# A change to a kernel

A Trainium2 kernel in Tile for eight cores. Each change is traced through the code before it is run; then its result is given, and at the end why.

## The inputs

From the reference program:

~~~python
kernel_name = 'mk_pixart_seq_d1_seqx_r2_deb1ea'
~~~

The reference program's inputs, by name, type and shape, before any split over the cores:

~~~text
x: bfloat16 [16, 512, 512]
ctx_1024: bfloat16 [16, 120, 512]
cond_1024: bfloat16 [16, 512]
L0_xcond_Wq: bfloat16 [512, 512]
L0_xcond_bq: bfloat16 [512]
L0_xcond_Wkv: bfloat16 [512, 1024]
L0_xcond_bkv: bfloat16 [1024]
L0_xcond_Wp: bfloat16 [512, 512]
L0_xcond_bp: bfloat16 [512]
L0_xcond_Wss_q: bfloat16 [512, 1024]
L0_xcond_bss_q: bfloat16 [1024]
L0_xcond_Wss_kv: bfloat16 [512, 1024]
L0_xcond_bss_kv: bfloat16 [1024]
~~~

## The kernel

This version passes the check below.

~~~python
import math
from concourse import act_sets, mybir
from concourse.masks import make_identity
from concourse.replica_groups import get_cc_xor_peer_info
BF = mybir.dt.bfloat16
F32 = mybir.dt.float32
ET = mybir.EngineType
AF = mybir.ActivationFunctionType
OP = mybir.AluOpType
AX = mybir.AxisListType
I32 = mybir.dt.int32
LIMIT = 1e25
WARM = 18
P = 128
NB = 2
S = 120
GROUPS = [list(range(8))]
W8 = ("core_a", "core_b", "hbm")
TANH_SET = [s.name for s in act_sets.SETS].index("exp_and_others")
LNEXP_SET = [s.name for s in act_sets.SETS].index("natural_log_exp_and_others")
def input_shard_spec():
    return {
        "x": (W8, None, None),
        "ctx_1024": (W8, None, None),
        "L0_xcond_Wss_q": (None, W8),
        "L0_xcond_bss_q": (W8,),
        "L0_xcond_Wss_kv": (None, W8),
        "L0_xcond_bss_kv": (W8,),
    }
class Plan:
    def __init__(self, bufs):
        self.bufs = bufs
        self.tasks = {}
    def add(self, name, engs, fn, deps=(), at=0.0, slot=None, uses=(), due=None):
        assert name not in self.tasks, name
        self.tasks[name] = dict(engs=engs, fn=fn, deps=list(deps) + [n.split(".")[0] for n in uses], at=at, slot=slot, uses=list(uses), due=due)
    def after(self, name, *others):
        self.tasks[name]["deps"] += others
    def run(self, free):
        done = set()
        for item in ORDER.split():
            name, eng = item.split(":")
            task = self.tasks[name]
            assert eng in task["engs"] and done.issuperset(task["deps"]), item
            task["fn"](eng)
            done.add(name)
        assert len(done) == len(self.tasks), set(self.tasks) - done
ORDER = """
ct:p th:a lnset:a sct:v ss:p w0:p ssm:v w1:p pre:p w2:p bn00:v w3:p bnc0:a xch:g late:q w4:p w5:p w6:p bn01:v
w7:p w8:p w9:p rs00:a w10:p w11:p rsc0:a w12:p xn00:v w13:p rs01:a w14:p xnc0:v xt00:p bnc1:v ctp0:p modt:p
bias:p mod:v biasv:v w15:p cm0a:v w16:p cm0b:a w17:p xm0a:v xm0b:a xn01:v kp0:p bn11:v rsc1:a xt10:p ke0:a
qp00:p bn10:v xnc1:v rs1:a vp0:p qe00:v xm10:a xn11:v xn10:v ctp1:p ve0:v s0:p cm1:a xt20:p bn20:v qp10:p
bn21:v xb2:g e0:a xt21:p qe10:v vp1:p xb1:g xm21:v kp1:p bn31:v rs2:a xb4:g xm20:a ve1:v pd0:p s1:p ke1:v
xn20:g r0:a po0:p xn21:v qp20:p bn30:v e1:a ot0:v qp21:p xb7:g qe20:v xt31:p xb5:g qe21:v rs3:a po1:p xm31:v
pd1:p s2:p xb0:g xn30:v xt30:p e2:a y0:p xm30:v xn31:g qp31:p yt0:v r1:a s3:p qe31:v qp30:p xb3:g e3:a ot1:v
xt41:p xb6:g qe30:v pd2:p po2:p xm41:v xt40:p r2:a s4:p xm40:v y1:p e4:a ot2:v pd3:p yt1:v qp41:p r3:a y2:p
qe41:v s5:p yt2:v pd4:p e5:a po3:p qp40:p ot3:v y3:p qe40:v r4:a s6:p yt3:v po4:p e6:a ot4:v pd5:p y4:p r5:a
s7:p yt4:v po5:p e7:a pd6:p ot5:v y5:p r6:a po6:p yt5:v pd7:p h0:p r7:a ot6:v y6:p po7:p yt6:v h1:p ot7:v
fine:v total:p flag:v y71:p y70:p yt71:v yt70:v
"""
def kernel(tc, ins, outs):
    nc = tc.nc
    out = outs[0]
    x, ctx, cond = ins["x"], ins["ctx_1024"], ins["cond_1024"]
    Wq, bq = ins["L0_xcond_Wq"], ins["L0_xcond_bq"]
    Wkv, bkv = ins["L0_xcond_Wkv"], ins["L0_xcond_bkv"]
    Wp, bp = ins["L0_xcond_Wp"], ins["L0_xcond_bp"]
    Wsq, bsq = ins["L0_xcond_Wss_q"], ins["L0_xcond_bss_q"]
    Wsk, bsk = ins["L0_xcond_Wss_kv"], ins["L0_xcond_bss_kv"]
    isq = 1.0 / math.sqrt(32.0)
    def act_set(i):
        nc.scalar.add_instruction(mybir.InstLoadActFuncSet(name=nc.get_next_instruction_name(), act_func_set_id=i, ins=[], outs=[]))
    with (
        tc.sbuf_pool(name="w", bufs=1) as wp,
        tc.sbuf_pool(name="wk", bufs=3) as wk,
        tc.sbuf_pool(name="wf", bufs=1) as wf,
        tc.psum_pool(name="ps", bufs=2) as ps,
        tc.psum_pool(name="pso", bufs=1) as pso,
        tc.psum_pool(name="pss", bufs=1) as pss,
        tc.manual_schedule(engines={ET.PE, ET.DVE, ET.Activation, ET.Pool, ET.SP}),
    ):
        act_set(TANH_SET)
        idn = wp.tile([P, P], BF, name="idn")
        make_identity(nc, idn[:])
        eps = wp.tile([P, 1], F32, name="eps")
        nc.vector.memset(eps[:], 1e-5)
        heat = wp.tile([P, 512], BF, name="heat")
        nc.vector.memset(heat[:], 0.0)
        ones = wp.tile([S, 32], BF, name="ones")
        nc.vector.memset(ones[:], 1.0)
        ones_f = wp.tile([P, 16], F32, name="ones_f")
        nc.vector.memset(ones_f[:], 1.0)
        c_sb = wp.tile([16, 512], BF, name="c_sb")
        nc.sync.dma_start(out=c_sb[:], in_=cond[:, :])
        wss = wp.tile([P, 2, 4, P], BF, name="wss")
        nc.sync.dma_start(out=wss[:, 0, :, :], in_=Wsq.rearrange("(p k) f -> p k f", k=4))
        nc.sync.dma_start(out=wss[:, 1, :, :], in_=Wsk.rearrange("(p k) f -> p k f", k=4))
        x_sb = [[wp.tile([P, 2, 512], BF, name=f"x_sb{b}{h}") for h in range(2)] for b in range(NB)]
        def load_x(b, h):
            nc.sync.dma_start(out=x_sb[b][h][:], in_=x[b].rearrange("(p j) c -> p j c", j=4)[:, 2 * h:2 * h + 2, :])
        load_x(0, 0)
        bss = wp.tile([16, 256], BF, name="bss")
        nc.gpsimd.dma_start(out=bss[:, 0:128], in_=bsq[:].partition_broadcast(16))
        nc.gpsimd.dma_start(out=bss[:, 128:256], in_=bsk[:].partition_broadcast(16))
        ctx_sb = wp.tile([S, NB, 512], BF, name="ctx_sb")
        nc.sync.dma_start(out=ctx_sb[:], in_=ctx.rearrange("b s c -> s b c"))
        wkv = wp.tile([P, 4, 1024], BF, name="wkv")
        nc.sync.dma_start(out=wkv[:, :, 0:512], in_=Wkv.rearrange("(k p) f -> p k f", p=P)[:, :, 0:512])
        bqk = wp.tile([8, P], BF, name="bqk")
        nc.sync.dma_start(out=bqk[0:4, :], in_=bq.rearrange("(m p) -> m p", p=P))
        nc.sync.dma_start(out=bqk[4:8, :], in_=bkv[0:512].rearrange("(m p) -> m p", p=P))
        wq = wp.tile([P, 4, 512], BF, name="wq")
        bv_bc = wp.tile([S, 512], BF, name="bv_bc")
        wpj = wp.tile([P, 4, 512], BF, name="wpj")
        bp_bc = wp.tile([P, 512], BF, name="bp_bc")
        def late_loads(e):
            for k in range(2):
                nc.sync.dma_start(out=wq[:, 2 * k:2 * k + 2, :], in_=Wq.rearrange("(k p) f -> p k f", p=P)[:, 2 * k:2 * k + 2, :])
            load_x(0, 1)
            nc.sync.dma_start(out=wkv[:, :, 512:1024], in_=Wkv.rearrange("(k p) f -> p k f", p=P)[:, :, 512:1024])
            nc.sync.dma_start(out=bv_bc[:], in_=bkv[512:1024].partition_broadcast(S))
            load_x(1, 0)
            load_x(1, 1)
            for k in range(4):
                nc.sync.dma_start(out=wpj[:, k, :], in_=Wp.rearrange("(k p) f -> p k f", p=P)[:, k, :])
            nc.sync.dma_start(out=bp_bc[:], in_=bp[:].partition_broadcast(P))
        AT = dict(c=10.8, wss=11.7, x00=12.7, bss=12.6, ctx=13.4, wk=15.0, bqk=15.2, wq=17.0, x01=17.9, wv=19.5, bv=19.9, x10=20.7, x11=21.5, wp=23.1, bp=23.5)
        th = wp.tile([P, 4, 16], F32, name="th")
        sct = wp.tile([P, 4, 16], BF, name="sct")
        ssm = wp.tile([16, 256], BF, name="ssm")
        ssr = wp.tile([16, NB, P], BF, name="ssr")
        mod = wp.tile([P, NB, 16], F32, name="mod")
        bqk_sb = wp.tile([P, 8], F32, name="bqk_sb")
        ev = [wp.tile([P, 8, 512], BF, name=f"ev{u}") for u in range(8)]
        cn = wp.tile([S, NB, 512], BF, name="cn")
        cT = wp.tile([P, 4, NB, S], BF, name="cT")
        kT = wp.tile([P, 4, NB, S], BF, name="kT")
        v_sb = [wp.tile([S, 512], BF, name=f"v_sb{b}") for b in range(NB)]
        hT = [wp.tile([P, 4, 512], BF, name=f"hT{b}") for b in range(NB)]
        qT = [wp.tile([P, 4, 512], BF, name=f"qT{b}") for b in range(NB)]
        guard = wp.tile([P, 2, 8], F32, name="guard")
        nc.vector.memset(guard[:], 0.0)
        nmc = wp.tile([S, 1], F32, name="nmc")
        sqc = wp.tile([S, 1], F32, name="sqc")
        stc = wp.tile([S, 6], F32, name="stc")
        mvc = wp.tile([S, 2], F32, name="mvc")
        lvc = wp.tile([S, NB], F32, name="lvc")
        rsc = wp.tile([S, NB], F32, name="rsc")
        T = {}
        plan = Plan({"g": 2, "o": 1, "d": 1, "s": 1})
        add = plan.add
        def bank(tag, shape, dt, name):
            return (ps if tag == "g" else pso).tile(shape, dt, name=name, tag=tag)
        for w in range(WARM):
            def f(e, w=w):
                if w == 0:
                    T["heat"] = bank("d", [P, 512], F32, "heat_ps")
                nc.tensor.matmul(T["heat"][:, 0:256], lhsT=heat[:, 0:P], rhs=heat[:, 0:256], start=True, stop=True)
            add(f"w{w}", {"p": 0.132}, f, at=12.5, deps=[f"w{w - 1}"] if w else [], slot=None if w else "d", uses=["w0"] if w else [])
        def f(e):
            T["ct"] = bank("g", [P, 4, 16], BF, "ct_ps")
            for k in range(4):
                nc.tensor.transpose(T["ct"][:, k, :], c_sb[:].rearrange("b (p k) -> b k p", k=4)[:, k, :], idn[0:16, 0:16])
        add("ct", {"p": 0.07}, f, at=AT["c"], slot="g")
        def f(e):
            nc.scalar.activation(out=th[:], in_=T["ct"][:], func=AF.Tanh, scale=0.5)
            act_set(LNEXP_SET)
        add("th", {"a": 0.2}, f, uses=["ct"])
        add("sct", {"v": 0.14}, lambda e: nc.vector.scalar_tensor_tensor(out=sct[:], in0=th[:], scalar=1.0, in1=T["ct"][:], op0=OP.add, op1=OP.mult), deps=["th"], uses=["ct"])
        add("lnset", {"a": 1.3}, lambda e: None, deps=["th"])
        def f(e):
            T["ss"] = bank("g", [16, 2, P], F32, "ss_ps")
            for t in range(2):
                for k in range(4):
                    nc.tensor.matmul(T["ss"][:, t, :], lhsT=sct[:, k, :], rhs=wss[:, t, k, :], start=(k == 0), stop=(k == 3))
        add("ss", {"p": 0.53}, f, deps=["sct"], at=11.5, slot="g")
        def f(e):
            nc.vector.scalar_tensor_tensor(out=ssm[:], in0=T["ss"][:].rearrange("b t c -> b (t c)"), scalar=0.5, in1=bss[:], op0=OP.mult, op1=OP.add)
            nc.vector.tensor_copy(out=wq[0:16, 0, 0:2], in_=ssm[:, 0:2])
        add("ssm", {"v": 0.4}, f, uses=["ss"], at=AT["bss"])
        add("late", {"q": 1.0}, late_loads, deps=["ssm"])
        def f(e):
            with tc.collective(replica_groups=GROUPS, shared_outs=[ssr[:]], sems=1) as cc:
                n = cc.remote_dma_broadcast_einops(ssr[:], ssm[:], remote_sem=cc.sems[0], rearrange="R (S b) (t c) -> S (R t) b c", sizes={"t": 2, "b": 2})
                cc.wait_inc(cc.sems[0], n, acquire=[ssr[:]])
        add("xch", {"g": 2.55}, f, deps=["ssm"])
        def f(e):
            T["pre"] = pss.tile([P, 4, 1024], BF, name="pre", tag="sp")
            T["prea"] = bank("o", [P, 512], BF, "prea")
        add("pre", {"p": 0.0}, f, deps=["ss"], slot="s+o")
        def f(e):
            T["bias"] = T["pre"][:, 2, 64:72]
            nc.tensor.transpose(T["bias"], bqk[:], idn[0:8, 0:8])
        add("bias", {"p": 0.03}, f, at=AT["bqk"], deps=["pre"])
        add("biasv", {"v": 0.08}, lambda e: nc.vector.tensor_copy(out=bqk_sb[:], in_=T["bias"]), deps=["bias"], uses=["pre.s"])
        def f(e):
            T["mod"] = T["pre"][:, 2, 0:32].rearrange("p (b c) -> p b c", b=NB)
            for b in range(NB):
                nc.tensor.transpose(T["mod"][:, b, :], ssr[:, b, :], idn[0:16, 0:16])
        add("modt", {"p": 0.09}, f, deps=["xch", "pre"])
        def f(e):
            nc.vector.tensor_scalar(out=mod[:, :, 0:8], in0=T["mod"][:, :, 0:8], scalar1=1.0, scalar2=None, op0=OP.add)
            nc.vector.tensor_copy(out=mod[:, :, 8:16], in_=T["mod"][:, :, 8:16])
        add("mod", {"v": 0.17}, f, deps=["modt"], uses=["pre.s"])
        xn = [wp.tile([P, 2, 512], BF, name=f"xn{i}") for i in range(4)]
        srcs = {"c0": (ctx_sb[:, 0, :], S, cn[:, 0, :]), "c1": (ctx_sb[:, 1, :], S, cn[:, 1, :])}
        for i in range(4):
            for j in range(2):
                srcs[f"{i}{j}"] = (x_sb[i // 2][i % 2][:, j, :], P, xn[i][:, j, :])
        def moments(group, eng, members, at):
            mv = wp.tile([P, len(members), 2], F32, name=f"mv_{group}")
            lv = wp.tile([P, 2, len(members)], F32, name=f"lv_{group}")
            if any(srcs[m][1] < P for m in members):
                nc.vector.memset(mv[:], 1.0)
            for g, m in enumerate(members):
                src, n, dst = srcs[m]
                if eng == "v":
                    sm = wp.tile([P, 6], F32, name=f"sm_{m}")
                    def f(e, src=src, n=n, sm=sm, g=g):
                        nc.vector.bn_stats(out=sm[0:n, :], in_=src)
                        nc.vector.bn_aggr(out=mv[0:n, g, :], in_=sm[0:n, :])
                    add(f"bn{m}", {"v": 0.8}, f, at=at[g])
                else:
                    def f(e, src=src, n=n, g=g):
                        j1 = wk.tile([P, 512], BF, name="junk")
                        nc.scalar.activation(out=j1[0:n, :], in_=src, func=AF.Identity, scale=-1.0 / 512, accum_out=mv[0:n, g, 0:1])
                        j2 = wk.tile([P, 512], BF, name="junk")
                        nc.scalar.activation(out=j2[0:n, :], in_=src, func=AF.Square, bias=mv[0:n, g, 0:1], accum_out=mv[0:n, g, 1:2])
                    add(f"bn{m}", {"a": 1.35}, f, at=at[g], deps=["lnset"])
            def f(e):
                nc.scalar.activation(out=lv[:, 0, :], in_=mv[:, :, 1], func=AF.Ln, bias=eps[:], scale=1.0 if eng == "v" else 1.0 / 512)
                nc.scalar.activation(out=lv[:, 1, :], in_=lv[:, 0, :], func=AF.Exp, scale=-0.5)
            add(f"rs{group}", {"a": 0.45}, f, deps=[f"bn{m}" for m in members] + ["lnset"])
            for g, m in enumerate(members):
                src, n, dst = srcs[m]
                add(f"xn{m}", {"v": 0.33, "g": 2.04} if m[0] in "23" else {"v": 0.33}, lambda e, src=src, n=n, dst=dst, g=g: (nc.vector if e == "v" else nc.gpsimd).tensor_scalar(out=dst, in0=src, scalar1=mv[0:n, g, 0:1], scalar2=lv[0:n, 1, g:g + 1], op0=OP.subtract if eng == "v" else OP.add, op1=OP.mult), deps=[f"rs{group}"])
        moments("c0", "a", ["c0"], [AT["ctx"]])
        moments("00", "v", ["00"], [AT["x00"]])
        moments("01", "v", ["01"], [AT["x00"]])
        moments("c1", "v", ["c1"], [AT["ctx"]])
        for i in range(1, 4):
            moments(str(i), "v", [f"{i}0", f"{i}1"], [AT[f"x{i // 2}{i % 2}"]] * 2)
        def modulate(e, out_, in_, b, k, t):
            s_, b_ = mod[:, b, 2 * k + t:2 * k + t + 1], mod[:, b, 8 + 2 * k + t:8 + 2 * k + t + 1]
            if e == "a":
                nc.scalar.activation(out=out_, in_=in_, func=AF.Identity, scale=s_, bias=b_)
            else:
                nc.vector.tensor_scalar(out=out_, in0=in_, scalar1=s_, scalar2=b_, op0=OP.mult, op1=OP.add)
        def f(e):
            for kk in range(2):
                T["ctp0", kk] = (T["prea"][:, 0:256] if kk else T["pre"][:, 0, 0:256]).rearrange("p (k q) -> p k q", k=2)
                for k in range(2):
                    c = (2 * kk + k) * P
                    nc.tensor.transpose(T["ctp0", kk][:, k, 0:S], cn[:, 0, c:c + P], idn[0:S, 0:S])
        add("ctp0", {"p": 0.25}, f, deps=["xnc0", "pre"])
        for kk in range(2):
            def f(e, kk=kk):
                for k in range(2):
                    modulate(e, cT[:, 2 * kk + k, 0, :], T["ctp0", kk][:, k, 0:S], 0, 2 * kk + k, 1)
            add(f"cm0{'ab'[kk]}", {["v", "a"][kk]: [0.5, 0.68][kk]}, f, deps=["mod", "ctp0"], uses=["pre." + "so"[kk]])
        def f(e):
            T["ctp1"] = bank("g", [P, 4, P], BF, "ctp")
            for k in range(4):
                nc.tensor.transpose(T["ctp1"][:, k, 0:S], cn[:, 1, k * P:(k + 1) * P], idn[0:S, 0:S])
        add("ctp1", {"p": 0.25}, f, deps=["xnc1"], slot="g")
        def f(e):
            for k in range(4):
                modulate(e, cT[:, k, 1, :], T["ctp1"][:, k, 0:S], 1, k, 1)
        add("cm1", {"a": 1.36, "v": 1.0}, f, deps=["mod"], uses=["ctp1"])
        def f(e):
            for kk in range(2):
                T["xt0", kk] = (T["prea"][:, 256:512] if kk else T["pre"][:, 0, 256:512]).rearrange("p (k q) -> p k q", k=2)
                for k in range(2):
                    c = (2 * kk + k) * P
                    nc.tensor.transpose(T["xt0", kk][:, k, :], xn[0][:, 0, c:c + P], idn[:])
        add("xt00", {"p": 0.26}, f, deps=["xn00", "pre"])
        for kk in range(2):
            def f(e, kk=kk):
                for k in range(2):
                    modulate(e, hT[0][:, 2 * kk + k, 0:P], T["xt0", kk][:, k, :], 0, 2 * kk + k, 0)
            add(f"xm0{'ab'[kk]}", {["v", "a"][kk]: [0.5, 0.7][kk]}, f, deps=["mod", "xt00"], uses=["pre." + "so"[kk]])
        CHUNKS = [(0,), (1,), (2, 3), (4, 5), (6, 7)]
        for i, us in enumerate(CHUNKS):
            b, n = us[0] // 4, len(us)
            q0 = us[0] % 4 * P
            for kk in range(n if i else 0):
                tag = "od"[(i + kk) % 2] if i < 3 else "g"
                kn = 4 // n
                def f(e, i=i, us=us, kk=kk, tag=tag, n=n, kn=kn, b=b):
                    T["xt", i, kk] = bank(tag, [P, kn, n, P], BF, "xtp")
                    for j, u in enumerate(us):
                        for k in range(kn):
                            c = (kn * kk + k) * P
                            nc.tensor.transpose(T["xt", i, kk][:, k, j, :], xn[u // 2][:, u % 2, c:c + P], idn[:])
                add(f"xt{i}{kk}", {"p": 0.26}, f, deps=[f"xn{u // 2}{u % 2}" for u in us], slot=tag)
                def f(e, i=i, kk=kk, b=b, n=n, kn=kn, q0=q0):
                    for k in range(kn):
                        modulate(e, hT[b][:, kn * kk + k, q0:q0 + n * P], T["xt", i, kk][:, k, :, :].rearrange("p j q -> p (j q)"), b, kn * kk + k, 0)
                add(f"xm{i}{kk}", {"a": 0.91, "v": 0.64} if n == 2 else {"a": 1.4, "v": 1.0}, f, deps=["mod"], uses=[f"xt{i}{kk}"])
        def evac_bias(e, out_, in_, col):
            if e == "v":
                nc.vector.tensor_tensor(out=out_, in0=in_, in1=bqk_sb[:, col:col + in_.shape[1]].unsqueeze(2).to_broadcast([P, in_.shape[1], in_.shape[2]]), op=OP.add)
            else:
                for i in range(in_.shape[1]):
                    nc.scalar.activation(out=out_[:, i, :], in_=in_[:, i, :], func=AF.Identity, bias=bqk_sb[:, col + i:col + i + 1])
        for b in range(NB):
            def f(e, b=b):
                T["kp", b] = bank("g", [P, 4, S], F32, "kp")
                for m in range(4):
                    for k in range(4):
                        nc.tensor.matmul(T["kp", b][:, m, :], lhsT=wkv[:, k, m * P:(m + 1) * P], rhs=cT[:, k, b, :], start=(k == 0), stop=(k == 3))
            add(f"kp{b}", {"p": 1.0}, f, deps=["cm1"] if b else ["cm0a", "cm0b", f"w{WARM - 1}"], at=AT["wk"], slot="g")
            add(f"ke{b}", {"v": 0.57, "a": 0.98}, lambda e, b=b: evac_bias(e, kT[:, :, b, :], T["kp", b][:], 4), deps=["biasv"], uses=[f"kp{b}"])
        for b in range(NB):
            def f(e, b=b):
                T["vp", b] = bank("g", [S, 512], F32, "vp")
                for k in range(4):
                    nc.tensor.matmul(T["vp", b][:], lhsT=cT[:, k, b, :], rhs=wkv[:, k, 512:1024], start=(k == 0), stop=(k == 3))
            add(f"vp{b}", {"p": 1.05}, f, deps=["cm1"] if b else ["cm0a", "cm0b"], at=AT["wv"], slot="g")
            add(f"ve{b}", {"v": 0.6}, lambda e, b=b: nc.vector.tensor_tensor(out=v_sb[b][:], in0=T["vp", b][:], in1=bv_bc[:], op=OP.add), uses=[f"vp{b}"], at=AT["bv"])
        for i, us in enumerate(CHUNKS):
            b, n = us[0] // 4, len(us)
            q0 = us[0] % 4 * P
            for mm in range(n):
                mn = 4 // n
                def f(e, i=i, b=b, mm=mm, n=n, mn=mn, q0=q0):
                    T["qp", i, mm] = bank("g", [P, mn, n * P], F32, "qp")
                    for mi in range(mn):
                        m = mn * mm + mi
                        for k in range(4):
                            nc.tensor.matmul(T["qp", i, mm][:, mi, :], lhsT=wq[:, k, m * P:(m + 1) * P], rhs=hT[b][:, k, q0:q0 + n * P], start=(k == 0), stop=(k == 3))
                add(f"qp{i}{mm}", {"p": 1.08}, f, deps=[f"xm{i}{kk}" for kk in range(n)] if i else ["xm0a", "xm0b"], at=AT["wq"], slot="g")
                add(f"qe{i}{mm}", {"v": 0.6, "a": 0.72 if n == 2 else 0.98}, lambda e, i=i, b=b, mm=mm, n=n, mn=mn, q0=q0: evac_bias(e, qT[b][:, mn * mm:mn * mm + mn, q0:q0 + n * P], T["qp", i, mm][:], mn * mm), deps=["biasv"], uses=[f"qp{i}{mm}"])
        pr = {}
        for u in range(8):
            b = u // 4
            q0 = u % 4 * P
            i = [i for i, us in enumerate(CHUNKS) if u in us][0]
            def f(e, u=u, b=b, q0=q0):
                T["sp", u] = pss.tile([P, 4, 4, P], F32, name="sp", tag="sp")
                for m in range(4):
                    for j in range(4):
                        nc.tensor.matmul(T["sp", u][0:S, j, m, :], lhsT=kT[32 * j:32 * j + 32, m, b, :], rhs=qT[b][32 * j:32 * j + 32, m, q0:q0 + P], start=True, stop=True)
            add(f"s{u}", {"p": 0.26}, f, deps=[f"ke{b}"] + [f"qe{i}{mm}" for mm in range(len(CHUNKS[i]))], slot="s")
            def f(e, u=u):
                pr[u] = wk.tile([S, 4, 4, P], BF, name="pr")
                nc.scalar.activation(out=pr[u][:], in_=T["sp", u][0:S], func=AF.Exp, scale=isq, accum_out=guard[0:S, 1, u:u + 1])
            add(f"e{u}", {"a": 1.87}, f, uses=[f"s{u}"])
        xb, yt = {}, {}
        for u in range(8):
            b, j = u // 4, u % 4
            xb[u] = wp.tile([P, 512], F32, name=f"xb{u}")
            yt[u] = wp.tile([P, 512], BF, name=f"yt{u}")
            add(f"xb{u}", {"g": 1.11}, lambda e, u=u, b=b, j=j: nc.gpsimd.tensor_tensor(out=xb[u][:], in0=x_sb[b][j // 2][:, j % 2, :], in1=bp_bc[:], op=OP.add), at=AT["bp"], deps=["xch"])
            def f(e, u=u):
                if u < 7:
                    T["d", u] = bank("d", [P, 4, P], F32, "dp")[:]
                else:
                    last = pss.tile([P, 4, 4, P], F32, name="last", tag="sp")
                    T["d", u], T["o", u] = last[:, 0], last[:, 1]
                for m in range(4):
                    for j in range(4):
                        nc.tensor.matmul(T["d", u][32 * j:32 * j + 32, m, :], lhsT=ones[:], rhs=pr[u][:, j, m, :], start=True, stop=True)
            add(f"pd{u}", {"p": 0.27}, f, deps=[f"e{u}"], slot="d" if u < 7 else "s")
            def f(e, u=u, b=b):
                if u < 7:
                    T["o", u] = bank("o", [P, 4, P], F32, "op")[:]
                for m in range(4):
                    for j in range(4):
                        nc.tensor.matmul(T["o", u][32 * j:32 * j + 32, m, :], lhsT=v_sb[b][:, 128 * m + 32 * j:128 * m + 32 * j + 32], rhs=pr[u][:, j, m, :], start=True, stop=True)
            if u < 7:
                add(f"po{u}", {"p": 0.27}, f, deps=[f"e{u}", f"ve{b}"], slot="o")
            else:
                add(f"po{u}", {"p": 0.27}, f, deps=[f"e{u}", f"ve{b}"], uses=["pd7"])
            def f(e, u=u):
                T["ld", u] = wk.tile([P, 4, P], F32, name="ld")
                nc.scalar.activation(out=T["ld", u][:], in_=T["d", u], func=AF.Ln)
                T["rd", u] = wk.tile([P, 4, P], F32, name="rd")
                nc.scalar.activation(out=T["rd", u][:], in_=T["ld", u][:], func=AF.Exp, scale=-1.0, accum_out=guard[:, 0, u:u + 1])
            add(f"r{u}", {"a": 1.22}, f, uses=[f"pd{u}"])
            def f(e, u=u):
                T["oT", u] = wk.tile([P, 4, P], BF, name="oT")
                nc.vector.tensor_tensor(out=T["oT", u][:], in0=T["o", u], in1=T["rd", u][:], op=OP.mult)
            add(f"ot{u}", {"v": 0.6}, f, deps=[f"r{u}"] + ([] if u < 7 else ["po7"]), uses=[f"po{u}" if u < 7 else "pd7"])
            def f(e, u=u):
                if u < 6:
                    T["y", u] = bank("g", [P, 512], F32, "yp")
                for k in range(4):
                    nc.tensor.matmul(T["y", u][:], lhsT=T["oT", u][:, k, :], rhs=wpj[:, k, :], start=(k == 0), stop=(k == 3))
            if u < 7:
                add(f"y{u}", {"p": 1.05}, f, deps=[f"ot{u}"], at=AT["wp"], slot="g" if u < 6 else None, uses=[] if u < 6 else ["h0"])
            if u < 7:
                add(f"yt{u}", {"v": 0.6}, lambda e, u=u: nc.vector.tensor_tensor(out=yt[u][:], in0=T["y", u][:], in1=xb[u][:], op=OP.add), deps=[f"xb{u}", f"y{u}"], uses=[f"y{u}" if u < 6 else "h0"], due=3.0 * (7 - u))
        def warm(name, slot, n, after):
            def f(e):
                T[slot] = bank("g", [P, 512], F32, "yp")
                for i in range(n):
                    nc.tensor.matmul(T[slot][:], lhsT=heat[:, 0:P], rhs=heat[:], start=True, stop=True)
            add(name, {"p": 0.263 * n}, f, deps=[after], slot="g")
        warm("h0", ("y", 6), 2, "s7")
        warm("h1", ("y7", 0), 4, "po7")
        for hh in range(2):
            def f(e, hh=hh):
                if hh == 1:
                    T["y7", hh] = bank("g", [P, 512], F32, "yp")
                for k in range(4):
                    nc.tensor.matmul(T["y7", hh][:, 0:256], lhsT=T["oT", 7][:, k, :], rhs=wpj[:, k, 256 * hh:256 * hh + 256], start=(k == 0), stop=(k == 3))
            add(f"y7{hh}", {"p": 0.53}, f, deps=["ot7", "h1"], slot="g" if hh else None, uses=[] if hh else ["h1"])
            add(f"yt7{hh}", {"v": 0.34}, lambda e, hh=hh: nc.vector.tensor_tensor(out=yt[7][:, 256 * hh:256 * hh + 256], in0=T["y7", hh][:, 0:256], in1=xb[7][:, 256 * hh:256 * hh + 256], op=OP.add), deps=["xb7", f"y7{hh}"], uses=["y71" if hh else "h1"])
        fine = wp.tile([P, 16], F32, name="fine")
        count = wp.tile([P, 1], F32, name="count")
        flag = wp.tile([16, 16], BF, name="flag")
        flags = wp.tile([16, 8, 16], BF, name="flags")
        def f(e):
            nc.vector.tensor_scalar(out=fine[:], in0=guard[:].rearrange("p a u -> p (a u)"), scalar1=LIMIT, scalar2=None, op0=OP.is_lt)
            nc.vector.tensor_reduce(out=count[:], in_=fine[:], axis=AX.X, op=OP.add)
        add("fine", {"v": 0.25}, f, deps=[f"r{u}" for u in range(8)])
        def f(e):
            T["total"] = bank("d", [16, 16], F32, "total")
            nc.tensor.matmul(T["total"][:], lhsT=ones_f[:, 0:16], rhs=count[:].to_broadcast([P, 16]), start=True, stop=True)
        add("total", {"p": 0.06}, f, deps=["fine"], slot="d")
        add("flag", {"v": 0.1}, lambda e: nc.vector.tensor_scalar(out=flag[:], in0=T["total"][:], scalar1=P * 16 - 0.5, scalar2=None, op0=OP.is_lt), uses=["total"])
        plan.after("y70", "total")
        plan.after("yt70", "flag")
        plan.after("modt", "ctp0", "xt00")
        plan.after("xt00", "w14")
        plan.after("ctp0", "w14")
        plan.after("bias", "modt")
        plan.after("xn00", "ssm")
        plan.after("xn01", "xm0a")
        plan.after("bnc1", "xn00", "xnc0")
        plan.after("xm0a", "cm0a")
        plan.after("xm0b", "cm0b")
        plan.after("rsc1", "xm0b")
        plan.after("rs1", "xm0b")
        plan.after("bn10", "xm0a")
        plan.after("bn11", "xm0a")
        plan.after("ctp1", "modt")
        plan.after("xn01", "xn00", "xnc0")
        plan.run({"p": 8.6, "a": 10.3, "v": 8.9, "g": 11.0, "q": 12.0, "w": 0.0})
        PARTS = [(u, slice(0, 512)) for u in range(7)] + [(7, slice(0, 256)), (7, slice(256, 512))]
        def gather(cc, src, dst, lo, hi):
            for arm in tc.SwitchCoreId([ET.Pool, ET.SP], n=128):
                rank = arm.logical % 8
                if rank != 0:
                    info = get_cc_xor_peer_info(arm.logical, rank)
                    for sem, (u, cs) in list(zip(cc.sems, PARTS))[lo:hi]:
                        cc.remote_dma(dst[u][:, rank, cs], src[u][:, cs], remote_sem=sem, pid=info.peer_pid, routing_id=info.peer_routing_id, dma_engine_mask=info.peer_dma_mask)
                else:
                    if lo == 0:
                        cc.wait_entry_barrier(synchronizes=[])
                    tot = sum(get_cc_xor_peer_info(arm.logical, r).peer_dma_mask.bit_count() for r in range(1, 8))
                    for sem, (u, cs) in list(zip(cc.sems, PARTS))[lo:hi]:
                        b, j = u // 4, u % 4
                        ov = out.rearrange("(r b) (p j) c -> b j p r c", b=2, j=4)[b, j]
                        if u < 7:
                            nc.sync.dma_start(out=ov[:, 0, :], in_=src[u][:, :])
                        cc.wait_inc(sem, tot, acquire=[dst[u][:, :, cs]])
                        nc.sync.dma_start(out=ov[:, 1:8, cs], in_=dst[u][:, 1:8, cs])
                    if hi == len(PARTS):
                        nc.sync.dma_start(out=ov[:, 0, :], in_=src[7][:, :])
        with tc.collective(replica_groups=GROUPS, shared_outs=[e[:] for e in ev] + [flags[:]], sems=10) as cc:
            gather(cc, yt, ev, 0, 7)
            n = cc.remote_dma_broadcast_einops(flags[:], flag[:], remote_sem=cc.sems[9], repeat="R p f -> S p R f")
            gather(cc, yt, ev, 7, 9)
            cc.wait_inc(cc.sems[9], n, acquire=[flags[:]])
        worst = wp.tile([1, 1], I32, name="worst")
        nc.vector.tensor_reduce(out=worst[:], in_=flags[0:1, :, 0], axis=AX.X, op=OP.max)
        redo = nc.values_load(worst[0:1, 0:1], min_val=0, max_val=1)
        with tc.If(redo > 0):
            for u in range(8):
                b, q0 = u // 4, u % 4 * P
                sp = pss.tile([P, 4, 4, P], F32, name="sp", tag="sp")
                for m in range(4):
                    for j in range(4):
                        nc.tensor.matmul(sp[:, j, m, 0:S], lhsT=qT[b][32 * j:32 * j + 32, m, q0:q0 + P], rhs=kT[32 * j:32 * j + 32, m, b, :], start=True, stop=True)
                mx = wf.tile([P, 4, 4], F32, name="mx")
                nc.vector.tensor_reduce(out=mx[:], in_=sp[:, :, :, 0:S], axis=AX.X, op=OP.max)
                nm = wf.tile([P, 4, 4], F32, name="nm")
                nc.vector.tensor_scalar(out=nm[:], in0=mx[:], scalar1=-isq, scalar2=None, op0=OP.mult)
                pe = wf.tile([P, 4, 4, S], BF, name="pe")
                den = wf.tile([P, 4, 4], F32, name="den")
                for j in range(4):
                    for m in range(4):
                        nc.scalar.activation(out=pe[:, j, m, :], in_=sp[:, j, m, 0:S], func=AF.Exp, scale=isq, bias=nm[:, j, m:m + 1], accum_out=den[:, j, m:m + 1])
                rc = wf.tile([P, 4, 4], F32, name="rc")
                nc.vector.reciprocal(out=rc[:], in_=den[:])
                pn = wf.tile([P, 4, 4, S], BF, name="pn")
                nc.vector.tensor_tensor(out=pn[:], in0=pe[:], in1=rc[:].unsqueeze(3).to_broadcast([P, 4, 4, S]), op=OP.mult)
                pr2 = wk.tile([S, 4, 4, P], BF, name="pr")
                for h in range(2):
                    tp = ps.tile([S, 2, 4, P], BF, name="tp", tag="g")
                    for j in range(2):
                        for m in range(4):
                            nc.tensor.transpose(tp[:, j, m, :], pn[:, 2 * h + j, m, :], idn[:])
                    nc.scalar.copy(out=pr2[:, 2 * h:2 * h + 2, :, :], in_=tp[:])
                op = pso.tile([P, 4, P], F32, name="op", tag="o")
                for m in range(4):
                    for j in range(4):
                        nc.tensor.matmul(op[32 * j:32 * j + 32, m, :], lhsT=v_sb[b][:, 128 * m + 32 * j:128 * m + 32 * j + 32], rhs=pr2[:, j, m, :], start=True, stop=True)
                oT = wk.tile([P, 4, P], BF, name="oT")
                nc.scalar.copy(out=oT[:], in_=op[:])
                yp = ps.tile([P, 512], F32, name="yp", tag="g")
                for k in range(4):
                    nc.tensor.matmul(yp[:], lhsT=oT[:, k, :], rhs=wpj[:, k, :], start=(k == 0), stop=(k == 3))
                nc.vector.tensor_tensor(out=yt[u][:], in0=yp[:], in1=xb[u][:], op=OP.add)
            with tc.collective(replica_groups=GROUPS, shared_outs=[e[:] for e in ev], sems=9) as cc2:
                gather(cc2, yt, ev, 0, 9)
~~~

## The check

Each version is built for the chip and then run in the instruction-level simulator with its race detector on. The run must end, and the outputs must be finite and agree with the reference within bounds. A version can fail by a data race, a semaphore race, a deadlock, NaN or inf, wrong values, a read of memory that it has not written, or a refusal by the build. The simulator fills memory that was never written with NaN and refuses most reads of bytes that still belong to an earlier tile. Tile gives a tile its slot at its first write; tiles of one tag take their slots in the order in which the code first writes them, while other ready work may be reordered; a deadlock over slots is found when the kernel is built.

## Change 1, to the kernel above

~~~diff
--- before.py
+++ after.py
@@ -9,7 +9,7 @@
 OP = mybir.AluOpType
 AX = mybir.AxisListType
 I32 = mybir.dt.int32
-LIMIT = 1e25
+LIMIT = 1e17
 WARM = 18
 P = 128
 NB = 2
@@ -46,17 +46,17 @@
             done.add(name)
         assert len(done) == len(self.tasks), set(self.tasks) - done
 ORDER = """
-ct:p th:a lnset:a sct:v ss:p w0:p ssm:v w1:p pre:p w2:p bn00:v w3:p bnc0:a xch:g late:q w4:p w5:p w6:p bn01:v
-w7:p w8:p w9:p rs00:a w10:p w11:p rsc0:a w12:p xn00:v w13:p rs01:a w14:p xnc0:v xt00:p bnc1:v ctp0:p modt:p
-bias:p mod:v biasv:v w15:p cm0a:v w16:p cm0b:a w17:p xm0a:v xm0b:a xn01:v kp0:p bn11:v rsc1:a xt10:p ke0:a
-qp00:p bn10:v xnc1:v rs1:a vp0:p qe00:v xm10:a xn11:v xn10:v ctp1:p ve0:v s0:p cm1:a xt20:p bn20:v qp10:p
-bn21:v xb2:g e0:a xt21:p qe10:v vp1:p xb1:g xm21:v kp1:p bn31:v rs2:a xb4:g xm20:a ve1:v pd0:p s1:p ke1:v
-xn20:g r0:a po0:p xn21:v qp20:p bn30:v e1:a ot0:v qp21:p xb7:g qe20:v xt31:p xb5:g qe21:v rs3:a po1:p xm31:v
-pd1:p s2:p xb0:g xn30:v xt30:p e2:a y0:p xm30:v xn31:g qp31:p yt0:v r1:a s3:p qe31:v qp30:p xb3:g e3:a ot1:v
-xt41:p xb6:g qe30:v pd2:p po2:p xm41:v xt40:p r2:a s4:p xm40:v y1:p e4:a ot2:v pd3:p yt1:v qp41:p r3:a y2:p
-qe41:v s5:p yt2:v pd4:p e5:a po3:p qp40:p ot3:v y3:p qe40:v r4:a s6:p yt3:v po4:p e6:a ot4:v pd5:p y4:p r5:a
-s7:p yt4:v po5:p e7:a pd6:p ot5:v y5:p r6:a po6:p yt5:v pd7:p h0:p r7:a ot6:v y6:p po7:p yt6:v h1:p ot7:v
-fine:v total:p flag:v y71:p y70:p yt71:v yt70:v
+ct:p th:a lnset:a sct:v ss:p bn00:v w0:p w1:p w2:p w3:p bnc0:a ssm:v w4:p w5:p bn01:v pre:p w6:p xch:g late:q
+w7:p w8:p w9:p rs00:a w10:p w11:p rsc0:a xn00:v w12:p w13:p rs01:a w14:p xnc0:v xt00:p bnc1:v ctp0:p modt:p
+bias:p w15:p w16:p mod:v cm0a:v cm0b:a w17:p xm0a:v xm0b:a xn01:v kp0:p biasv:v bn10:v rsc1:a xt10:p ke0:a
+vp0:p bn11:v qp00:p bn20:v rs1:a xm10:a xn10:v xn11:v ve0:v xt20:p qe00:a bn21:v xt21:p qp10:p xb5:g xnc1:v
+xm20:a xm21:v s0:p rs2:a ctp1:p qe10:v xb1:g e0:a cm1:v qp21:p xb0:g xn21:v kp1:p bn31:v qe21:a xb6:g xn20:v
+s1:p ke1:v qp20:p xb3:g e1:a bn30:v xt31:p xb2:g qe20:v po0:p pd0:p rs3:a xm31:v s2:p xb7:g r0:a xt30:p xn31:v
+vp1:p xm30:v xb4:g e2:a gd0:v qp31:p ot0:v xn30:g pd1:p ve1:v po1:p r1:a s3:p qe31:v qp30:p e3:a gd1:v y0:p
+qe30:v ot1:v pd2:p xt41:p yt0:v r2:a s4:p po2:p xm41:v y1:p e4:a gd2:v ot2:v xt40:p pd3:p yt1:v po3:p r3:a s5:p
+xm40:v y2:p ot3:v e5:a qp41:p gd3:v yt2:v pd4:p po4:p qe41:v r4:a qp40:p y3:p gd4:v qe40:a ot4:v pd5:p yt3:v
+s6:p r5:a y4:p e6:a po5:p gd5:v yt4:v ot5:v pd6:p po6:p r6:a s7:p y5:p e7:a ot6:v h0:p yt5:v y6:p gd6:v pd7:p
+yt6:v po7:p r7:a h1:p ot7:v gd7:v y71:p fine:v yt71:v total:p y70:p flag:v yt70:v
 """
 def kernel(tc, ins, outs):
     nc = tc.nc
@@ -117,7 +117,8 @@
             for k in range(2):
                 nc.sync.dma_start(out=wq[:, 2 * k:2 * k + 2, :], in_=Wq.rearrange("(k p) f -> p k f", p=P)[:, 2 * k:2 * k + 2, :])
             load_x(0, 1)
-            nc.sync.dma_start(out=wkv[:, :, 512:1024], in_=Wkv.rearrange("(k p) f -> p k f", p=P)[:, :, 512:1024])
+            for k in range(2):
+                nc.sync.dma_start(out=wkv[:, 2 * k:2 * k + 2, 512:1024], in_=Wkv.rearrange("(k p) f -> p k f", p=P)[:, 2 * k:2 * k + 2, 512:1024])
             nc.sync.dma_start(out=bv_bc[:], in_=bkv[512:1024].partition_broadcast(S))
             load_x(1, 0)
             load_x(1, 1)
@@ -138,8 +139,7 @@
         v_sb = [wp.tile([S, 512], BF, name=f"v_sb{b}") for b in range(NB)]
         hT = [wp.tile([P, 4, 512], BF, name=f"hT{b}") for b in range(NB)]
         qT = [wp.tile([P, 4, 512], BF, name=f"qT{b}") for b in range(NB)]
-        guard = wp.tile([P, 2, 8], F32, name="guard")
-        nc.vector.memset(guard[:], 0.0)
+        guard = wp.tile([P, 8], F32, name="guard")
         nmc = wp.tile([S, 1], F32, name="nmc")
         sqc = wp.tile([S, 1], F32, name="sqc")
         stc = wp.tile([S, 6], F32, name="stc")
@@ -344,8 +344,8 @@
             add(f"s{u}", {"p": 0.26}, f, deps=[f"ke{b}"] + [f"qe{i}{mm}" for mm in range(len(CHUNKS[i]))], slot="s")
             def f(e, u=u):
                 pr[u] = wk.tile([S, 4, 4, P], BF, name="pr")
-                nc.scalar.activation(out=pr[u][:], in_=T["sp", u][0:S], func=AF.Exp, scale=isq, accum_out=guard[0:S, 1, u:u + 1])
-            add(f"e{u}", {"a": 1.87}, f, uses=[f"s{u}"])
+                nc.scalar.activation(out=pr[u][:], in_=T["sp", u][0:S], func=AF.Exp, scale=isq)
+            add(f"e{u}", {"a": 1.77}, f, uses=[f"s{u}"])
         xb, yt = {}, {}
         for u in range(8):
             b, j = u // 4, u % 4
@@ -376,8 +376,12 @@
                 T["ld", u] = wk.tile([P, 4, P], F32, name="ld")
                 nc.scalar.activation(out=T["ld", u][:], in_=T["d", u], func=AF.Ln)
                 T["rd", u] = wk.tile([P, 4, P], F32, name="rd")
-                nc.scalar.activation(out=T["rd", u][:], in_=T["ld", u][:], func=AF.Exp, scale=-1.0, accum_out=guard[:, 0, u:u + 1])
-            add(f"r{u}", {"a": 1.22}, f, uses=[f"pd{u}"])
+                nc.scalar.activation(out=T["rd", u][:], in_=T["ld", u][:], func=AF.Exp, scale=-1.0)
+            add(f"r{u}", {"a": 1.15}, f, uses=[f"pd{u}"])
+            def f(e, u=u):
+                both = wf.tile([P, 4, P], BF, name="both")
+                nc.vector.scalar_tensor_tensor(out=both[:], in0=T["d", u], scalar=1.0, in1=T["rd", u][:], op0=OP.mult, op1=OP.add, accum_out=guard[:, u:u + 1])
+            add(f"gd{u}", {"v": 0.66}, f, deps=[f"r{u}"], uses=[f"pd{u}"])
             def f(e, u=u):
                 T["oT", u] = wk.tile([P, 4, P], BF, name="oT")
                 nc.vector.tensor_tensor(out=T["oT", u][:], in0=T["o", u], in1=T["rd", u][:], op=OP.mult)
@@ -407,19 +411,19 @@
                     nc.tensor.matmul(T["y7", hh][:, 0:256], lhsT=T["oT", 7][:, k, :], rhs=wpj[:, k, 256 * hh:256 * hh + 256], start=(k == 0), stop=(k == 3))
             add(f"y7{hh}", {"p": 0.53}, f, deps=["ot7", "h1"], slot="g" if hh else None, uses=[] if hh else ["h1"])
             add(f"yt7{hh}", {"v": 0.34}, lambda e, hh=hh: nc.vector.tensor_tensor(out=yt[7][:, 256 * hh:256 * hh + 256], in0=T["y7", hh][:, 0:256], in1=xb[7][:, 256 * hh:256 * hh + 256], op=OP.add), deps=["xb7", f"y7{hh}"], uses=["y71" if hh else "h1"])
-        fine = wp.tile([P, 16], F32, name="fine")
+        fine = wp.tile([P, 8], F32, name="fine")
         count = wp.tile([P, 1], F32, name="count")
         flag = wp.tile([16, 16], BF, name="flag")
         flags = wp.tile([16, 8, 16], BF, name="flags")
         def f(e):
-            nc.vector.tensor_scalar(out=fine[:], in0=guard[:].rearrange("p a u -> p (a u)"), scalar1=LIMIT, scalar2=None, op0=OP.is_lt)
+            nc.vector.tensor_scalar(out=fine[:], in0=guard[:], scalar1=LIMIT, scalar2=None, op0=OP.is_lt)
             nc.vector.tensor_reduce(out=count[:], in_=fine[:], axis=AX.X, op=OP.add)
-        add("fine", {"v": 0.25}, f, deps=[f"r{u}" for u in range(8)])
+        add("fine", {"v": 0.25}, f, deps=[f"gd{u}" for u in range(8)])
         def f(e):
             T["total"] = bank("d", [16, 16], F32, "total")
             nc.tensor.matmul(T["total"][:], lhsT=ones_f[:, 0:16], rhs=count[:].to_broadcast([P, 16]), start=True, stop=True)
         add("total", {"p": 0.06}, f, deps=["fine"], slot="d")
-        add("flag", {"v": 0.1}, lambda e: nc.vector.tensor_scalar(out=flag[:], in0=T["total"][:], scalar1=P * 16 - 0.5, scalar2=None, op0=OP.is_lt), uses=["total"])
+        add("flag", {"v": 0.1}, lambda e: nc.vector.tensor_scalar(out=flag[:], in0=T["total"][:], scalar1=P * 8 - 0.5, scalar2=None, op0=OP.is_lt), uses=["total"])
         plan.after("y70", "total")
         plan.after("yt70", "flag")
         plan.after("modt", "ctp0", "xt00")
~~~

### Trace

1. The hunks, in order.
- `LIMIT` goes from 1e25 to 1e17.
- `ORDER` is rewritten, with new tasks `gd0`..`gd7`. It touches the tags "g" (2 slots), "o", "d" and "sp" (1 each), and the tags of pool `wk` (3).
- The V half of `wkv` is loaded by two DMAs over k pairs.
- `guard` shrinks from [P, 2, 8] to [P, 8], and its memset goes.
- `e{u}` loses its `accum_out`.
- `r{u}` loses its `accum_out`. `gd{u}` is new: DVE reads PSUM `T["d", u]` and SBUF `T["rd", u]`, and writes `both` (pool `wf`) and `guard[:, u:u + 1]`.
- `fine` becomes [P, 8], its dependencies become `gd{u}`, and the flag threshold becomes `P * 8 - 0.5`.

2. The V load. With k = 0 the DMA covers `wkv[:, 0:2, 512:1024]`, with k = 1 `wkv[:, 2:4, 512:1024]`. Source and destination use the same slice, so all four k rows that `vp{b}` reads are written. Closed.

3. Is `gd{u}` legal? `in0=T["d", u]` is [P, 4, P] fp32 in PSUM: one bank for u < 7, and `last[:, 0]` for u = 7. `in1` is [P, 4, P] fp32 in SBUF and `both` is [P, 4, P] bf16 in SBUF. The Trainium skill's PSUM page allows a VectorE instruction at most one tensor input from PSUM, and here there is one. The narrow output goes to SBUF, so the 4-byte rule for PSUM writes does not apply. With only one SBUF tensor input, the two-quadrant hang condition cannot arise. The accumulator column is fp32. The Trainium skill does not say whether `scalar_tensor_tensor` accepts `accum_out`; this remains a residual risk.

4. Who writes `guard` now that the memset is gone? The old `e{u}` wrote only S = 120 partitions, which left rows 120..127 to the memset. The new writer is `accum_out=guard[:, u:u + 1]` with 128-partition inputs. `pd{u}` writes `32 * j:32 * j + 32` for j = 0..3, so all 128 rows of d are written, and `rd` is written on all rows as well. `fine` depends on all eight `gd{u}`, so every column is written before the read.

5. The counts. `fine` holds 8 ones per partition, `count` is 8, and `total` is 128 * 8 = 1024. The flag is 1024 < 1023.5, which is false and gives 0. One bad entry gives 1023, hence 1. The guarded value is a sum of 512 terms d + 1/d: a large d or a tiny d both push it up, as the two old columns did. A lower limit can only cause more recomputation through the unchanged `If` path. No wrong value follows.

6. Does the order satisfy the asserts of `Plan.run`? The start: `ct th lnset sct ss`, then `bn00` (no dependencies), `bnc0` after `lnset`, `ssm` after `ss`, `pre`, then `xch` and `late` after `ssm`. Next come `rs00`, `rsc0`, `xn00`, `rs01`, `w14`, `xnc0`, `xt00`, `bnc1`, `ctp0`, `modt`, `bias`; the extra edges on `modt`, `bias` and `bnc1` hold. Then `mod cm0a cm0b w17 xm0a xm0b xn01 kp0 biasv`, with `ke0` after `biasv`. In the middle, `s2` needs `ke0`, `qe20` and `qe21`, and all three stand before it. `xt41` needs `xn30` and `xn31`; `xn30:g` is allowed because its key starts with 3. `qe00:a`, `qe21:a` and `qe40:a` are in that task's engine set. At the end, `total` precedes `y70` and `flag` precedes `yt70`. The names `gd0`..`gd7`, `xb0`..`xb7`, `s0`..`s7`, `yt0`..`yt6` and `w0`..`w17` each occur once. No assert fires.

7. Does "d" (1 slot) close a cycle? Its sequence is heat, `xt10`, `xt21`, `pd0`..`pd6`, `total`. `xt10` follows `w17`; `xt21` follows `xm10`; `pd0` follows `xm21`. The new last reader is `gd{u}`: `gd0` stands before `pd1`, `gd1` before `pd2`, `gd2` before `pd3`, `gd3` before `pd4`, `gd4` before `pd5`, `gd5` before `pd6`, `gd6` before `total`. Each release comes earlier in the common order, so no engine waits on its own later work.

8. "o" and "sp". `xt20` follows `cm0b` and `xm0b`; `po0` follows `xm20`; each `po{u+1}` for u = 0..5 follows `ot{u}`. For "sp", `s0` follows `mod`, `biasv`, `cm0a` and `xm0a`, including the postponed `biasv`. Each `s{u+1}` follows `e{u}`, and `last` at `pd7` follows `e7`. `last` keeps its slot until `gd7` and `ot7`; the next "sp" tile lies in the `If` block.

9. "g" (2 slots): for each tile it is enough that the tile two before it is finished.
- Start: `kp0` after `sct` (ct); `vp0` after `ssm` (ss); `qp00` after `ke0`; `qp10` after `ve0`; `ctp1` after `qe00`; `qp21` after `qe10`; `kp1` after `cm1`; `qp20` after `qe21`.
- Middle: `xt31` after `ke1`; `xt30` after `qe20`; `vp1` after `xm31`; `qp31` after `xm30`; `qp30` after `ve1`; `y0` after `qe31`; `xt41` after `qe30`; `y1` after `yt0`; `xt40` after `xm41`; `y2` after `yt1`; `qp41` after `xm40`; `qp40` after `yt2`; `y3` after `qe41`.
- End: `y4` after `qe40`; `y5` after `yt3`; `h0` after `yt4`; `h1` after `yt5`; `y71`, which allocates its tile, after `yt6`. `y70` reuses the h1 tile.
All close.

10. The `wk` tags. `e3` reuses the slot of `pr[0]` after `pd0` and `po0`; `e7` reuses that of `pr[4]` after `pd4` and `po4`. `rd` gains the reader `gd{u}`: `r3` stands after `ot0` and `gd0`, `r7` after `gd4` and `ot4`. `ot3` follows `y0`, and `ot7` follows `y4`. No cycle here either.

11. Can `gd` collide in a PSUM bank? `gd{u}` reads `rd`, written by the second ACTIVATE of `r{u}`, which needs `ld` from the first. The ScalarE read of d is therefore finished before `gd` starts. The next PE write into that bank waits for the release of the d tile. For u = 7, `gd7` reads bank 0 of `last` and `ot7` reads bank 1, both on DVE, after `pd7` and `po7`. The postponed `biasv` reads `pre` bank 2, and the later `s0` writes wait for the release of that tile.

12. `both` has one slot in `wf` and is written only by DVE, with no reader, so reuse follows a single engine. `gd7` to `fine` is a same-engine read after write through an accumulator, and the skill's VectorE page warns that the DRAIN does not make that safe. Tile tracks `guard[:, u:u + 1]` as an output and generates the semaphore, as it must for `bn_stats` followed by `bn_aggr`. `both` adds 1 KiB per partition while `guard` and `fine` shrink: small growth, sum skipped.

13. Removed accumulations: nothing else reads the old `guard[0:S, 1, u]`. The collectives and their ten semaphores are untouched, and `xch` still precedes every `xb` on Pool. `bss` is read by `ssm` through tracked tiles, so moving `ssm` behind `bn00` changes timing only.

14. Weighing: no fault is found. The riskiest new access is the DVE read of d in `gd{u}` while the single "d" slot cycles. It is closed by `uses=[f"pd{u}"]` together with the placement of each `gd{u}` before the next `pd`. What remains is whether the builder accepts `accum_out` on that instruction. The forecast is a pass.

Verdict before the run: it passes the check (chance of passing: 85 in 100).

### Result

The version passed the check.

## Why change 1 passed

A near version deadlocked:

~~~text
concourse.bass_interp.DeadlockException: Deadlock detected!
Tile dp_839 (needed by I-840, InstMatmult from kernel.py::363) is waiting for a slot of tag 'd' of pool 'pso' (bufs=1); all of that tag's slots are held by dp_784.
If the tiles on a line above must be live at the same time, raise bufs= for their tag or give some of them another tag.
Core 0, ins I-841, InstMatmult from kernel.py::363 deadlocked waiting for instruction I-840, InstMatmult from kernel.py::363 to start in instruction I-841
Core 0, ins I-842, InstMatmult from kernel.py::363 deadlocked waiting for instruction I-840, InstMatmult from kernel.py::363 to start in instruction I-842
[cut]
~~~

From that version to this one:

~~~diff
--- before.py
+++ after.py
@@ -47,15 +47,15 @@
         assert len(done) == len(self.tasks), set(self.tasks) - done
 ORDER = """
-ct:p th:a lnset:a sct:v ss:p w0:p ssm:v w1:p pre:p w2:p bn00:v w3:p bnc0:a xch:g late:q w4:p w5:p w6:p bn01:v
-w7:p w8:p w9:p rs00:a w10:p w11:p rsc0:a w12:p xn00:v w13:p rs01:a w14:p xnc0:v xt00:p bnc1:v ctp0:p modt:p
-bias:p mod:v biasv:v w15:p cm0a:v w16:p cm0b:a w17:p xm0a:v xm0b:a xn01:v kp0:p bn11:v rsc1:a xt10:p ke0:a
-qp00:p bn10:v xnc1:v rs1:a vp0:p qe00:v xm10:a xn11:v xn10:v ctp1:p ve0:v s0:p cm1:a xt20:p bn20:v qp10:p
-bn21:v xb2:g e0:a xt21:p qe10:v vp1:p xb1:g xm21:v kp1:p bn31:v rs2:a xb4:g xm20:a ve1:v pd0:p s1:p ke1:v
-xn20:g r0:a po0:p xn21:v qp20:p bn30:v e1:a ot0:v gd0:v qp21:p xb7:g qe20:v xt31:p xb5:g qe21:v rs3:a po1:p
-xm31:v pd1:p s2:p xb0:g xn30:v xt30:p e2:a y0:p xm30:v xn31:g qp31:p yt0:v r1:a s3:p qe31:v qp30:p xb3:g e3:a
-ot1:v gd1:v xt41:p xb6:g qe30:v pd2:p po2:p xm41:v xt40:p r2:a s4:p xm40:v y1:p e4:a ot2:v gd2:v pd3:p yt1:v
-qp41:p r3:a y2:p qe41:v s5:p yt2:v pd4:p e5:a po3:p qp40:p ot3:v gd3:v y3:p qe40:v r4:a s6:p yt3:v po4:p e6:a
-ot4:v gd4:v pd5:p y4:p r5:a s7:p yt4:v po5:p e7:a pd6:p ot5:v gd5:v y5:p r6:a po6:p yt5:v pd7:p h0:p r7:a ot6:v
-gd6:v y6:p po7:p yt6:v h1:p ot7:v gd7:v fine:v total:p flag:v y71:p y70:p yt71:v yt70:v
+ct:p th:a lnset:a sct:v ss:p bn00:v w0:p w1:p w2:p w3:p bnc0:a ssm:v w4:p w5:p bn01:v pre:p w6:p xch:g late:q
+w7:p w8:p w9:p rs00:a w10:p w11:p rsc0:a xn00:v w12:p w13:p rs01:a w14:p xnc0:v xt00:p bnc1:v ctp0:p modt:p
+bias:p w15:p w16:p mod:v cm0a:v cm0b:a w17:p xm0a:v xm0b:a xn01:v kp0:p biasv:v bn10:v rsc1:a xt10:p ke0:a
+vp0:p bn11:v qp00:p bn20:v rs1:a xm10:a xn10:v xn11:v ve0:v xt20:p qe00:a bn21:v xt21:p qp10:p xb5:g xnc1:v
+xm20:a xm21:v s0:p rs2:a ctp1:p qe10:v xb1:g e0:a cm1:v qp21:p xb0:g xn21:v kp1:p bn31:v qe21:a xb6:g xn20:v
+s1:p ke1:v qp20:p xb3:g e1:a bn30:v xt31:p xb2:g qe20:v po0:p pd0:p rs3:a xm31:v s2:p xb7:g r0:a xt30:p xn31:v
+vp1:p xm30:v xb4:g e2:a gd0:v qp31:p ot0:v xn30:g pd1:p ve1:v po1:p r1:a s3:p qe31:v qp30:p e3:a gd1:v y0:p
+qe30:v ot1:v pd2:p xt41:p yt0:v r2:a s4:p po2:p xm41:v y1:p e4:a gd2:v ot2:v xt40:p pd3:p yt1:v po3:p r3:a s5:p
+xm40:v y2:p ot3:v e5:a qp41:p gd3:v yt2:v pd4:p po4:p qe41:v r4:a qp40:p y3:p gd4:v qe40:a ot4:v pd5:p yt3:v
+s6:p r5:a y4:p e6:a po5:p gd5:v yt4:v ot5:v pd6:p po6:p r6:a s7:p y5:p e7:a ot6:v h0:p yt5:v y6:p gd6:v pd7:p
+yt6:v po7:p r7:a h1:p ot7:v gd7:v y71:p fine:v yt71:v total:p y70:p flag:v yt70:v
 """
 def kernel(tc, ins, outs):
~~~

The change gives the "d" bank a new last reader. That tag has one slot, since `pso` has `bufs=1`. Previously `r{u}` was the last to read `T["d", u]`; now `gd{u}` reads it on DVE, so for u < 6 `pd{u+1}` cannot write until `gd{u}` has read; `pd7` writes an "sp" tile, and `total` is the next "d" tile after `pd6`.

The near version kept the old order and inserted the `gd` tasks: `pd3 ... r3 ... pd4:p e5:a po3:p qp40:p ot3:v gd3:v`. The `pd4` matmul needs the slot that `gd3` frees. On DVE, `gd3` stands behind `ot3`, which needs `po3`, and `po3` stands behind `pd4` on PE. That is a cycle.

The message fits: a `dp` tile waits for tag 'd' of `pso`, and another `dp` holds its only slot. It does not give the unit, but the printed near order does: only `gd3` and `gd5` stand behind the next `pd` that writes a "d" tile, and `po5` stands before `pd6`, so only units 3 and 4 close a cycle.

The old order was sound in the kernel before the change because `r3` released the bank and stands before `pd4`.

The new order writes `pd3:p yt1:v po3:p r3:a ... ot3:v ... gd3:v yt2:v pd4:p`, so both `po3` and `gd3` come before `pd4`. Every other `gd{u}` up to `gd5` also precedes `pd{u+1}`, and `gd6` precedes `total`. The message and the printed pool give the single held slot; that it is held until the last reader is how Tile releases a tile, after all of its accesses.

The trace in hindsight. The forecast was right. Step 7 decided it: it walks the "d" tiles and places `gd3` before `pd4`, which is exactly where the near version broke, and step 14 names that read as the riskiest access and the placement as what closes it. The "o", "sp" and "g" walks in steps 8 and 9 recount correctly.

One loose count in step 13: "The collectives and their ten semaphores". The three collectives declare `sems=1`, `sems=10` and `sems=9`, twenty in all; their being untouched is true.

The pass settles step 3's open doubt for the build: `scalar_tensor_tensor` with `accum_out` is accepted there. It says nothing about a chip. Whether the recompute branch ran is not shown.

To carry over. When a change adds a later reader to a tile in a one-slot tag, place that reader before the tag's next first write, and check that what stands ahead of the reader on its engine needs nothing queued behind that write.
